# A change to a kernel

A Trainium2 kernel in raw Bass. Each change is traced through the code before it is run; then its result is given, and at the end why.

## The inputs

From the reference program:

~~~python
kernel_name = 'mk_cond_resid_d4_seqx_r4_804f51'
~~~

The reference program's inputs, by name, type and shape:

~~~text
x: float32 [128, 64, 1024]
itok_B_0_15: int32 [128]
itok_B_78_3631: int32 [128]
itok_B_1_7: int32 [128]
itok_B_8_3872: int32 [128]
L0_cond_weights: float32 [16, 64, 64]
L1_cond_log_dt: float32 [64]
L1_cond_C: float32 [64, 64, 2]
L1_cond_log_A_real: float32 [64, 64]
L1_cond_A_imag: float32 [64, 64]
L1_cond_D: float32 [64]
L2_cond_weight: float32 [1024, 1024]
L2_cond_bias: float32 [1024]
L2_cond_lora_a_weights: float32 [8, 16, 1024]
L2_cond_lora_b_weights: float32 [8, 1024, 16]
L2_cond_scaling_factors: float32 [8]
L3_cond_log_dt: float32 [64]
L3_cond_C: float32 [64, 64, 2]
L3_cond_log_A_real: float32 [64, 64]
L3_cond_A_imag: float32 [64, 64]
L3_cond_D: float32 [64]
~~~

## The kernel

This version passes the check below. Parts that the changes do not touch are left out, as marked.

~~~python
import math
from contextlib import ExitStack
import concourse.bass as bass
from concourse import mybir
ALU = mybir.AluOpType
ACT = mybir.ActivationFunctionType
F32 = mybir.dt.float32
F16 = mybir.dt.float16
I32 = mybir.dt.int32
U8 = mybir.dt.uint8
P = 128
B, C, T = 128, 64, 1024
NBLK = T // P
NID, NADAPT, RANK = 16, 8, 16
XS, WS = 32.0, 64.0
FS = XS * WS
PAIRS = B // 2
NXIN = 4
GPAIRS = 4
STEPS = PAIRS // GPAIRS
NXH = 4
NPART = 4
HG = 4
NG = C // HG
TB = 16
CHUNK = TB * TB
NCH = T // CHUNK
TL = TB + 1
CH = 2 * C // NBLK
# ... lines 30 to 43 left out
def build(nc, x, ids0, len1, ids2, len3, w0, ssm1, ssm3, w2, bias2, lora_a, lora_b, lora_s, out):
    with ExitStack() as ctx:
        def sem(name):
            return ctx.enter_context(nc.semaphore(name))
        def sb(name, shape, dt):
            return ctx.enter_context(nc.sbuf_tensor(name, shape, dt))
        x1_dram = nc.dram_tensor("x1_scratch", [NBLK, 2, P, C, B // 2], F32).ap()
# ... lines 51 to 53 left out
        ps = ctx.enter_context(nc.psum_tensor("ps", [P, 8, 512], F32))
# ... lines 55 to 72 left out
        left_k = part_of(gbuf, 26.75, TL / 16)
        kf = part_of(gbuf, 28, 1)
# ... lines 75 to 95 left out
        xq = area(56, 64).rearrange("p (f k d b) -> p f k d b", f=2, k=2, d=C)
# ... lines 97 to 165 left out
        tables_ready = sem("tables_ready")
        k_summed = sem("k_summed")
        k_scaled = sem("k_scaled")
# ... lines 169 to 179 left out
        s0_even_out = sem("s0_even_out")
        s0_odd_out = sem("s0_odd_out")
        x1_kept = sem("x1_kept")
        x1_stored = [[sem(f"x1_stored{k}{part}") for part in range(NPART)] for k in range(2)]
# ... lines 184 to 195 left out
        x1_hi = sem("x1_hi")
        x1_lo = sem("x1_lo")
        g1_turned = sem("g1_turned")
        c1_summed = sem("c1_summed")
        c1_out = sem("c1_out")
# ... lines 201 to 207 left out
        x3_hi = sem("x3_hi")
        s2_out = sem("s2_out")
# ... lines 210 to 215 left out
        tab_stored = [sem(f"tab_stored{r}") for r in range(2)]
# ... lines 217 to 233 left out
        LOT_A, LOT_B, LOT_W = 0, 1, 2
        x_pairs = x.rearrange("(n q) c t -> (q c) n t", q=2)
        def lot_target(n, part):
            if isinstance(n, int) and n == LOT_B:
                return bt[:, part, :].rearrange("p (o j) -> p o j", j=NBLK)
            if isinstance(n, int) and n == LOT_A:
                return at[:, part, :, :]
            return w2t[:, bass.ds(n - LOT_W, 1), part].rearrange("p n k o -> p (n k) o")
        def turned_tiles(n):
            tiles = ps[:, 6:8, :].rearrange("p q (m o) -> p (q m) o", m=4)
# ... lines 244 to 249 stand in the diff
            at0 = NLEFT * LEFT + n * HG * TB
            return tab[r][:, :, at0:at0 + HG * TB].rearrange("p q (r j) -> p q r j", j=TB)
        def four(tile):
            return tile.rearrange("p (q r a) -> p q r a", q=HG, r=HG)
        def made(v, g):
            if v == 0:
                return 2 * g - 1 if isinstance(g, int) and g else (0 if isinstance(g, int) else 2 * g - 1)
            return 2 * NG - 1 if isinstance(g, int) and g == NG - 1 else 2 * g + 2
# ... lines 258 to 262 left out
        def _(sp):
# ... lines 264 to 266 left out
            for quarter in range(4):
                cols = slice(quarter * (C * C // 4), (quarter + 1) * (C * C // 4))
                sp.dma_start(w0n[0:NID, cols], w0.rearrange("i c d -> i (c d)")[:, cols]).then_inc(w0_loaded, 16)
            def load_x(i, l):
                at_least(sp, s0_summed, 2 * STEPS * i + 2 * (l - NXIN + 1))
                sp.dma_start(xin[:, l % NXIN], x_pairs[:, l * GPAIRS:(l + 1) * GPAIRS, bass.ds(2 * P * i, 2 * P)]).then_inc(
                    x_loaded[l % NXIN], 16)
            def store_x1(i, half, part):
                sp.wait_ge(s0_even_out, (2 * i + half + 1) * (STEPS // 2))
                sp.wait_ge(s0_odd_out, (2 * i + half + 1) * (STEPS // 2))
# ... lines 277 to 290 stand in the diff
            def load_g(v, g):
                src = bass.AP(krow_t, (HG * g) * (2 * KROW) + v * (C * 2 * KROW), [[1, P], [2 * KROW, HG], [KROW, 2], [1, CHUNK]])
                sp.dma_start((g1n, g3)[v], src).then_inc((g1_loaded, g3_loaded)[v], 16)
            def load_tab(v, g):
                sp.dma_start(tabs[v], tab_dram[bass.ds(NG * v + g, 1)].rearrange("o p n -> (o p) n")).then_inc(tab_loaded[v], 16)
            def load_x1(g, h, half):
                blocks = slice(half * (NBLK // 2), (half + 1) * (NBLK // 2))
                src = x1_dram.rearrange("k f p d b -> p d (k f) b")[:, bass.ds(HG * g + h, 1),
                                                                    half * NBLK:(half + 1) * NBLK].rearrange("p o k b -> p (o k) b")
# ... lines 300 to 305 left out
            sp.wait_ge(x1_stored[0][NPART - 1], 16 * NBLK // 2)
            sp.wait_ge(tab_stored[0], 16)
            load_tab(0, 0)
            sp.wait_ge(s0_summed, NBLK * STEPS)
# ... lines 310 to 313 left out
            for part in range(NPART):
                store_x1(NBLK // 2 - 1, 1, part)
            sp.wait_ge(krow_stored, 16 + 32 * (NBLK // 2 + 1))
            sp.wait_ge(tab_stored[0], 16 * (NBLK // 4 + 1))
# ... lines 318 to 321 left out
            for part in range(NPART):
                sp.wait_ge(x1_stored[1][part], 16 * NBLK // 2)
# ... lines 324 to 330 left out
            def body(g, more1, more2):
# ... lines 332 to 354 left out
                for h in range(HG):
                    sp.wait_ge(c3_past, HG * g + h + 1)
                    sp.dma_start(out[:, bass.ds(HG * g + h, 1), :].rearrange("b o t -> b (o t)"), outt[:, h]).then_inc(out_stored[h], 16)
                if isinstance(g, int) and g == 0:
                    sp.wait_ge(krow_stored, 16 + 32 * NBLK)
                    for r in range(2):
                        sp.wait_ge(tab_stored[r], 16 * NBLK // 2)
# ... lines 362 to 372 left out
        def _(pool):
# ... lines 374 to 381 left out
            nc.gpsimd.tensor_tensor(twin[:, :], ident[:, 0:C], ident[:, C:2 * C], ALU.add).then_inc(twin_ready, 1)
# ... lines 383 to 393 left out
            def make_tables(v, g):
# ... lines 395 to 415 left out
                decay = tabs[v][:, 0:2 * LEFT].rearrange("p (s h a) -> p h s a", s=2, a=TL)[:, :, :, TB:TL].to_broadcast([P, HG, 2, C])
                eye = twin[:, :].rearrange("p (o s n) -> p o s n", o=1, s=1).to_broadcast([P, HG, 2, C])
# ... lines 418 to 431 left out
            pool.wait_ge(zeros_ready, 2)
            pool.wait_ge(twin_ready, 1)
            for part in range(NPART):
# ... lines 435 to 440 stand in the diff
                past_of(g)
            body(0, True)
            with pool.Fori(1, NG - 1) as g:
# ... lines 444 to 446 left out
        def _(pe):
            pe.wait_ge(w0_ready, 1)
            src = w0n[0:NID, :].rearrange("i (c d) -> i d c", d=C)
            for dgroup in range(8):
                for e in range(8):
                    for q in range(2):
                        mm = nc.tensor.matmul(ps[q * C:(q + 1) * C, dgroup, e * PAIRS:(e + 1) * PAIRS], src[:, 8 * dgroup + e, :],
                                              onehot[:, :].rearrange("i (n q) -> i q n", q=2)[:, q, :], start=True, stop=True)
                mm.then_inc(pick_summed, 1)
            pe.wait_ge(pick_copied, 8)
            def turn_params():
                pe.wait_ge(params_ready, 1)
                nc.tensor.transpose(ps[:, 5, 0:NBLK], biasn[0:NBLK, :], ident[0:NBLK, 0:NBLK])
                for n in range(6):
# ... lines 461 to 473 stand in the diff
                if isinstance(n, int) and n == LOT_A:
                    pe.wait_ge(lrow_loaded[LOT_A], 16)
                elif isinstance(n, int) and n == LOT_B:
                    pe.wait_ge(lora_ready, 1)
                else:
                    pe.wait_ge(w2_ready, n - LOT_W + 1)
                at_least(pe, w2_hi, n)
                at_least(pe, w2_lo, n)
                rows = row_of(n, parity).rearrange("p (m i) -> p m i", m=NBLK)
                for m in range(NBLK):
                    mm = nc.tensor.transpose(ps[:, 6 + m // 4, (m % 4) * P:(m % 4 + 1) * P], rows[:, m], ident[:, :])
                mm.then_inc(w2_turned, 1)
            def stage0(i, first):
                for m in range(2 * STEPS):
                    n = 2 * STEPS * i + m
                    s = m % NXH
                    k, step, odd = m // STEPS, m % STEPS // 2, m % 2
                    blk = 2 * i + k
                    l = m // 2
                    if not odd:
                        pe.wait_ge(x_loaded[l % NXIN], 16 * (STEPS // NXIN * i + l // NXIN + 1))
                    at_least(pe, (s0_even_out, s0_odd_out)[odd], STEPS * i + m // 2 - 1)
                    for j in range(GPAIRS):
                        mm = nc.tensor.matmul(ps[:, s, j * P:(j + 1) * P], xin[:, l % NXIN, j, odd * P:(odd + 1) * P],
                                              pick[:, l * GPAIRS + j, :], start=True, stop=True)
                    mm.then_inc(s0_summed, 1)
                    if not odd:
                        continue
                    if first and k == 0:
                        if step == 1:
                            turn_params()
                        if step == 3:
                            turn_lot(LOT_A)
# ... lines 507 to 520 stand in the diff
                stage0(i, False)
            pe.wait_ge(s0_even_out, NBLK * STEPS // 2)
            pe.wait_ge(s0_odd_out, NBLK * STEPS // 2)
            x_of = ((x1h, x1l), (x3h, x3l))
            g_of = (g1, g3)
            def states(v, g, k):
                bank = ((7, 6, 7), (4, 5, 4))[v][k]
                if k == 0:
                    pe.wait_ge(u_turned[v], 32 * (g + 1))
                    if v == 0:
                        pe.wait_ge(x1_hi, HG * (g + 1))
                        pe.wait_ge(x1_lo, HG * (g + 1))
# ... lines 533 to 542 left out
                for h in range(HG):
                    o = ps[:, bank, h * B:(h + 1) * B]
                    for q, (part, xx) in enumerate([(0, hi), (0, lo), (1, hi)]):
                        for blk in range(2):
                            mm = nc.tensor.matmul(o, ut[v][:, part, 2 * h + blk, :], xx[:, h, 2 * k + blk, :],
                                                  start=(q == 0 and blk == 0), stop=(k == 0 and q == 2 and blk == 1))
                    if k:
                        for q, (part, ss) in enumerate([(0, 0), (0, 1), (1, 0)]):
# ... lines 551 to 562 stand in the diff
                for bank in range(2):
                    for d in range(2):
                        for q, (part, xx) in enumerate([(0, x1h), (0, x1l), (1, x1h)]):
                            o = ps[:, b0 + bank, :].rearrange("p (k b) -> p k b", k=4)
                            m = xx[:, h, 4 * bank:4 * bank + 4, :]
                            if d:
                                o = o.rearrange("p (k two) b -> p k two b", two=2)[:, :, 1, :]
# ... lines 570 to 576 stand in the diff
                    for d in range(2):
                        for q, (part, ss) in enumerate([(0, 0), (0, 1), (1, 0)]):
                            w = vd[0][:, part, h, d, :]
                            last = d == 1 and q == 2
                            if bank == 0:
                                mm = nc.tensor.matmul(ps[:, b0, (2 + d) * B:(3 + d) * B], w, st[0][ss][:, h, 0, :],
                                                      start=False, stop=last)
                            else:
                                o = ps[:, b0 + 1, :].rearrange("p (k two b) -> p k two b", k=2, two=2)[:, :, d, :]
                                mm = nc.tensor.matmul(o, w, st[0][ss][:, h, 1:3, :], start=False, stop=last)
                mm.then_inc(c1_summed, 1)
            def stage2(g):
# ... lines 589 to 591 left out
                for k in range(NBLK):
                    for q, (part, xx) in enumerate(products):
                        mm = nc.tensor.matmul(ps[:, 7, :], at[:, part, k, :], xx[:, :, k, :],
                                              start=(k == 0 and q == 0), stop=(k == NBLK - 1 and q == 2))
                mm.then_inc(low_summed, 1)
                def base(o):
                    if o >= 3:
                        pe.wait_ge(s2_out, NBLK * g + o - 2)
                    for k in range(NBLK):
                        for q, (part, xx) in enumerate(products):
                            nc.tensor.matmul(ps[:, 4 + o % 3, :], w2t[:, o, part, k, :], xx[:, :, k, :],
                                             start=(k == 0 and q == 0), stop=False)
                def delta(o):
# ... lines 605 to 607 left out
                    for q, (part, xx) in enumerate([(0, lowh), (0, lowl), (1, lowh)]):
                        mm = nc.tensor.matmul(ps[:, 4 + o % 3, :], bt[:, part, o * P:(o + 1) * P], xx, start=False, stop=(q == 2))
                    mm.then_inc(s2_summed, 1)
                base(0)
                for o in range(1, NBLK):
                    base(o)
# ... lines 614 to 619 stand in the diff
                    pe.wait_ge(g3_loaded, 16 * (g + 1))
                    pe.wait_ge(x3_hi, NBLK * (g + 1))
                    pe.wait_ge(x3_lo, NBLK * (g + 1))
                if h < 2:
                    pe.wait_ge(c1_out, conv1_sums_read(g, h))
                else:
                    pe.wait_ge(c3_out, HG * g + h - 1)
                for j in range(NBLK):
                    bank, c0 = b0 + j // 4, j % 4 // 2 * CHUNK
                    n, g0 = (CHUNK, 0) if j % 2 == 0 else (P, P)
                    for xx, parts in ((x3h, (0, 1)), (x3l, (0,))):
                        for part in parts:
                            nc.tensor.matmul(ps[:, bank, c0:c0 + n], xx[:, h, j, :], g3[:, h, part, g0:g0 + n],
                                             start=(j % 4 == 0 and xx is x3h and part == 0), stop=False,
                                             skip_group_check=True)
            def far3(g, h):
                b0 = 2 * (h % 2)
                pe.wait_ge(st_hi[1], (NCH - 1) * (g + 1))
                pe.wait_ge(st_lo[1], (NCH - 1) * (g + 1))
                for k in range(NCH - 1):
                    bank, c0 = b0 + (k + 1) // 2, (k + 1) % 2 * CHUNK
                    for ss, parts in ((0, (0, 1)), (1, (0,))):
                        for part in parts:
                            mm = nc.tensor.matmul(ps[:, bank, c0:c0 + CHUNK], st[1][ss][:, h, k, :],
                                                  vd[1][:, part, h, 1:3, :].rearrange("p n t -> p (n t)"), start=False, stop=(ss == 1),
                                                  skip_group_check=True)
                mm.then_inc(c3_summed, 1)
            def conv1_sums_read(g, h):
                if isinstance(g, int) and g == NG - 1:
                    return HG * NG
                return HG * (g + 1) + 3 + h
            near1(0, 0)
            near1(0, 1)
# ... lines 653 to 666 stand in the diff
                    states(0, g + 1, 0)
                    near1(g + 1, 0)
                    states(0, g + 1, 1)
                    near1(g + 1, 1)
# ... lines 671 to 676 left out
                    for h in range(2, HG):
                        near1(g + 1, h)
# ... lines 679 to 697 left out
        def _(act):
# ... lines 699 to 704 left out
            def store_k(c):
                act.wait_ge(k_split, c + 1)
                rows = krow.rearrange("v h s n -> (v h) s n")[bass.ds(c * CH, CH)]
                for part, half in enumerate((kh, kl)):
                    act.dma_start(rows[:, part, 0:CHUNK].rearrange("h (a b) -> a h b", a=TB),
                                  half[0:TB, :].rearrange("a (h b) -> a h b", h=CH)).then_inc(krow_stored, 16)
            def store_tab(c, r):
                act.wait_ge(tables_ready, c + 1)
                act.dma_start(tab_dram[bass.ds(c * HG, HG)].rearrange("q p n -> p q n"), tab[r]).then_inc(tab_stored[r], 16)
            for v in range(2):
# ... lines 715 to 720 left out
                act.dma_start(prm[0:TB, 320 + v * C:320 + (v + 1) * C], dd.rearrange("(o h) -> o h", o=1).to_broadcast([TB, C])).then_inc(ssm_loaded, 16)
# ... lines 722 to 729 left out
            for dgroup in range(8):
                if dgroup == 5:
                    act.wait_ge(angles_ready, 1)
                    nc.scalar.activation(prm[:, 704:832], prm[:, 704:832], ACT.Sin).then_inc(sines_ready, 1)
                    nc.scalar.activation(prm[:, 832:896], prm[:, 512:576], ACT.Tanh, scale=0.5).then_inc(sines_ready, 1)
                act.wait_ge(pick_summed, dgroup + 1)
                for q in range(2):
                    rows = slice(q * C, (q + 1) * C)
                    e = nc.scalar.activation(pick[rows, :, q * C + 8 * dgroup:q * C + 8 * dgroup + 8],
                                             ps[rows, dgroup, :].rearrange("p (e n) -> p n e", e=8), ACT.Copy, scale=FS)
                e.then_inc(pick_copied, 1)
                load_weights(dgroup)
            load_adapters()
            def copy_turned():
# ... lines 744 to 758 stand in the diff
                act.wait_ge(k_summed, c + 1)
                nc.scalar.activation(kf[0:TB, :], ps[0:TB, 4, 0:CH * TB], ACT.Copy, scale=WS).then_inc(k_scaled, 1)
            def lot_hi(n):
                act.wait_ge(w2_turned, n + 1)
                nc.scalar.activation(act_gate, pcol, ACT.Copy)
                nc.scalar.activation(lot_target(n, 0), turned_tiles(n), ACT.Copy,
                                     scale=WS).then_inc(w2_hi, 1)
            def copy_even(i, m):
                half, g = m // STEPS, m % STEPS // 2
                if g == 0:
                    for part in range(NPART):
                        at_least(act, x1_stored[half][part], 16 * i)
                    at_least(act, x1_kept, 2 * i + half - 1)
# ... lines 772 to 777 stand in the diff
                    blk = 2 * i + k
                    if m % 2 == 0:
                        continue
                    if m >= 3:
# ... lines 782 to 787 stand in the diff
                            copy_turned()
                        if step == 4:
                            lot_hi(LOT_A)
# ... lines 791 to 812 stand in the diff
                    act.wait_ge(x1_kept, NBLK)
                else:
                    act.wait_ge(x1_loaded[h], 32 * g)
                nc.scalar.activation(x1h[:, h], x1f[:, h], ACT.Copy, scale=XS / FS).then_inc(x1_hi, 1)
            def x2_split_hi(g, h):
                act.wait_ge(c1_out, HG * g + h + 1)
                nc.scalar.activation(x2h[:, h], x1f[:, h], ACT.Copy, scale=XS / FS).then_inc(x2_hi, 1)
            def table_hi(v, g):
# ... lines 821 to 826 left out
                if v == 1 and isinstance(g, int) and g == 0:
                    act.wait_ge(k_split, NBLK)
                vv = vd[v][:, 0].rearrange("p h n t -> p h (n t)")
                nc.scalar.activation(vv if v == 0 else vv[:, :, ::-1], v32.rearrange("p h n t -> p h (n t)"), ACT.Copy,
                                     scale=WS).then_inc(v_hi, 1)
            def bases_hi(v, g):
                n = made(v, g)
                act.wait_ge(u_made, n + 1)
                if v == 0:
                    if isinstance(g, int) and g == 1:
                        act.wait_ge(u_turned[0], 32)
                    at_least(act, u_turned[1], 32 * (g - 1))
                    at_least(act, c3_summed, HG * (g - 1))
                elif isinstance(g, int) and g == NG - 1:
                    act.wait_ge(u_turned[1], 32 * g)
                    act.wait_ge(c3_summed, HG * g)
                else:
                    act.wait_ge(u_turned[0], 32 * (g + 2))
                nc.scalar.activation(uh.rearrange("p (h t) -> p h t", h=HG)[:, :, ::-1], u32, ACT.Copy, scale=WS).then_inc(u_hi, 1)
            def state_hi(v, g, k):
                n = (NCH - 1) * g + k
                act.wait_ge(st_summed[v], n + 1)
                bank = ((7, 6, 7), (4, 5, 4))[v][k]
# ... lines 850 to 876 stand in the diff
                        bases_hi(0, g + 1)
                    if more1 and o == 2:
                        table_hi(0, g + 1)
                    if o == 4:
                        bases_hi(1, g)
# ... lines 882 to 895 left out
                for h in range(HG):
                    act.wait_ge(c3_summed, HG * g + h + 1)
                    at_least(act, out_stored[h], 16 * g)
                    nc.scalar.activation(outt[:, h].rearrange("p (m c) -> p m c", m=NCH),
                                         ps[:, 2 * (h % 2):2 * (h % 2) + 2, :].rearrange("p n (q c) -> p (n q) c", q=2)[:, :, ::-1],
                                         ACT.Copy, scale=1.0 / FS).then_inc(c3_out, 1)
# ... lines 902 to 909 left out
        def _(dve):
# ... lines 911 to 1014 left out
            ts(d_row[:, :], prm[0:TB, 320:448], 1.0, last_row, ALU.add, ALU.mult).then_inc(params_ready, 1)
# ... lines 1016 to 1029 left out
            def right_angles(c, r, i):
# ... lines 1031 to 1034 left out
                tt(four(angle_r), param(c, 0, TB), right_steps, ALU.mult).then_inc(table_angles, 1)
# ... lines 1036 to 1038 left out
            def adv_angles(c, r):
                table_link(round_off(left_slot(r, 1), four(angle_l), quarter_adv, half_adv[:, 0:1], half_adv[:, 1:2], c, 10), c, 12)
                tt(four(angle_l), param(c, 0, TL), left_steps, ALU.mult).then_inc(table_angles, 1)
            def combine_a(c, r):
                dve.wait_ge(table_sines, c + 1)
                at_least(dve, k_summed, c)
                tt(right_slot(r, 0), right_slot(r, 0), four(angle_r), ALU.mult)
                tt(left_slot(r, 0), left_slot(r, 0), four(angle_l), ALU.mult)
                table_link(tt(right_slot(r, 1), right_slot(r, 1), four(angle_r), ALU.mult), c, 13)
                table_link(tt(left_slot(r, 1), left_slot(r, 1), four(angle_l), ALU.mult), c, 14)
                nc.vector.tensor_copy(four(turn_r)[0:C, :, :, ::-1], right_slot(r, 0)[0:C])
                nc.vector.tensor_copy(four(turn_r)[C:2 * C, :, :, ::-1], right_slot(r, 1)[C:2 * C])
            def combine_b(c, r):
                tmp = four(left_tmp)
                tt(left_slot(r, 2), left_slot(r, 0), param(c, 2, TL), ALU.mult)
                table_link(tt(tmp, left_slot(r, 1), param(c, 3, TL), ALU.mult), c, 15)
                table_link(tt(left_slot(r, 2), left_slot(r, 2), tmp, ALU.add), c, 16)
                tt(left_slot(r, 3), left_slot(r, 1), param(c, 2, TL), ALU.mult)
                table_link(tt(tmp, left_slot(r, 0), param(c, 3, TL), ALU.mult), c, 17)
                table_link(tt(left_slot(r, 3), left_slot(r, 3), tmp, ALU.subtract), c, 18)
                tt(four(left_k)[:, :, :, ::-1], left_slot(r, 0), param(c, 4, TL), ALU.mult)
                table_link(tt(tmp, left_slot(r, 1), param(c, 5, TL), ALU.mult), c, 19)
                tt(four(left_k), four(left_k), tmp[:, :, :, ::-1], ALU.add).then_inc(tables_ready, 1)
            def split_k(c):
                dve.wait_ge(k_scaled, c + 1)
                dve.wait_ge(krow_stored, 32 * c + 16)
                k0 = kf.rearrange("p (h l) -> p h l", h=CH)[0:TB, :, TB - 1]
                tt(k0, k0, d_row[:, bass.ds(c * CH, CH)], ALU.add).then_inc(d_added, 1)
                dve.wait_ge(d_added, c + 1)
                nc.vector.tensor_copy(kh[0:TB, :], kf[0:TB, :]).then_inc(k_hi, 1)
                dve.wait_ge(k_hi, c + 1)
                tt(kl[0:TB, :], kf[0:TB, :], kh[0:TB, :], ALU.subtract).then_inc(k_split, 1)
            def lot_ready(n, parity=None):
                if isinstance(n, int) and n == LOT_W:
                    dve.wait_ge(wrow_loaded, 16 * NBLK)
                dve.wait_ge(w2_turned, n - 1)
                row = row_of(n, parity)
                ts(row, wrow[:, bass.ds(n - LOT_W, 1)].rearrange("p n i -> p (n i)"), 1.0, None, ALU.mult).then_inc(w2_copied, 1)
                dve.wait_ge(w2_copied, n - LOT_W + 1)
                own = row[:, bass.ds((n - LOT_W) * P, P)]
                tt(own, own, ident[:, :], ALU.add).then_inc(w2_ready, 1)
# ... lines 1080 to 1083 left out
            def lot_lo(n):
                dve.wait_ge(w2_hi, n + 1)
                stt(lot_target(n, 1), turned_tiles(n), WS, lot_target(n, 0),
                    ALU.mult, ALU.subtract).then_inc(w2_lo, 1)
            def copy_odd(i, m):
                half, g = m // STEPS, m % STEPS // 2
                if g == 0:
                    for part in range(NPART):
                        at_least(dve, x1_stored[half][part], 16 * i)
                dve.wait_ge(s0_summed, 2 * STEPS * i + m + 1)
                nc.vector.tensor_copy(xq[:, half, 1, :, 2 * GPAIRS * g:2 * GPAIRS * (g + 1)],
                                      ps[:, m % NXH, :].rearrange("p (b d) -> p d b", d=C)).then_inc(s0_odd_out, 1)
            def keep_x1(i, half):
                unit = 2 * i + half
                dve.wait_ge(s0_even_out, (unit + 1) * (STEPS // 2))
                dve.wait_ge(s0_odd_out, (unit + 1) * (STEPS // 2))
                for k in range(2):
                    kept = ts(x1f[:, :, bass.ds(2 * i + k, 1), half * (B // 2):(half + 1) * (B // 2)].rearrange("p h o b -> p (h o) b"),
                              xq[:, half, k, 0:HG, :], 1.0, None, ALU.mult)
                kept.then_inc(x1_kept, 1)
            def turned_bias():
                dve.wait_ge(params_turned, 1)
# ... lines 1106 to 1112 stand in the diff
                    if m >= 3:
                        copy_odd(i, m - 2)
                    elif not first:
                        copy_odd(i - 1, 2 * STEPS - 1)
                    if step == 1 and not (first and k == 0):
                        keep_x1(*((i, 0) if k else (i - 1, 1)))
                    if first and k == 0:
                        if step == 1:
                            turned_bias()
                        if step == 4:
                            lora_rows()
                        if step == 5:
                            lot_lo(LOT_A)
                        if step == 7:
                            lot_lo(LOT_B)
                    else:
                        if step == 0:
                            combine_b(blk - 1, 1 - k)
                        if first and step == 2:
                            lot_ready(LOT_W)
                        if first and step == 4:
                            adapter_scales()
# ... lines 1135 to 1144 stand in the diff
                        right_angles(blk, k, i)
                    if step == 2:
# ... lines 1147 to 1158 stand in the diff
                dve.wait_ge(g1_loaded, 16 * (g + 1))
                at_least(dve, c1_summed, HG * g)
                if isinstance(g, int) and g == 0:
                    dve.wait_ge(s0_summed, NBLK * STEPS)
                nc.vector.tensor_copy(g1.rearrange("p h s t -> p (h s) t")[:, :, ::-1],
                                      g1n.rearrange("p h s t -> p (h s) t")).then_inc(g1_turned, 1)
            def table_lo(v, g):
# ... lines 1166 to 1170 left out
                stt(lo, v32.rearrange("p h n t -> p h (n t)"), WS, hi, ALU.mult, ALU.subtract).then_inc(v_lo, 1)
            def bases_lo(v, g):
                dve.wait_ge(u_hi, made(v, g) + 1)
                lo, hi = [u.rearrange("p (h t) -> p h t", h=HG)[:, :, ::-1] for u in (ul, uh)]
                stt(lo, u32, WS, hi, ALU.mult, ALU.subtract).then_inc(u_lo, 1)
            def state_lo(v, g, k):
                n = (NCH - 1) * g + k
                bank = ((7, 6, 7), (4, 5, 4))[v][k]
                dve.wait_ge(st_hi[v], n + 1)
                stt(st[v][1][:, :, k, :], ps[:, bank, :].rearrange("p (h b) -> p h b", h=HG), XS / FS, st[v][0][:, :, k, :],
                    ALU.mult, ALU.subtract).then_inc(st_lo[v], 1)
            gate = small[:, 40:40 + 2 * HG]
            dve.wait_ge(masks_ready, NBLK + 1)
            def x1_split_lo(g, h):
                dve.wait_ge(x1_hi, HG * g + h + 1)
                stt(x1l[:, h], x1f[:, h], XS / FS, x1h[:, h], ALU.mult, ALU.subtract).then_inc(x1_lo, 1)
# ... lines 1187 to 1210 stand in the diff
                   adapter_scale[:, :].rearrange("p (o b) -> p o b", o=1).to_broadcast([P, HG, B]), ALU.mult).then_inc(low_scaled, 1)
                dve.wait_ge(low_hi, g + 1)
                tt(lowl.rearrange("p (h b) -> p h b", h=HG), lowf, lowh.rearrange("p (h b) -> p h b", h=HG),
# ... lines 1214 to 1219 left out
                for o in range(NBLK):
                    if o >= 2:
                        dve.wait_ge(x3_lo, NBLK * g + o - 1)
                    dve.wait_ge(x3_hi, NBLK * g + o + 1)
                    ts(x3f[:, o % 2], ps[:, 4 + o % 3, :].rearrange("p (h b) -> p h b", h=HG), XS / FS, biasx[:, o:o + 1],
# ... lines 1225 to 1230 stand in the diff
                        bases_lo(0, g + 1)
                    if more1 and o == 2:
                        table_lo(0, g + 1)
# ... lines 1234 to 1240 left out
                if more1:
# ... lines 1242 to 1246 left out
                    take_conv1(g + 1, 0)
                    state_lo(1, g, 2)
                    take_conv1(g + 1, 1)
                    x2_split_lo(g + 1, 0)
                    take_conv1(g + 1, 2)
                    x2_split_lo(g + 1, 1)
                    take_conv1(g + 1, 3)
# ... lines 1254 to 1265 left out
            for part in range(NPART):
                dve.wait_ge(x1_stored[1][part], 16 * NBLK // 2)
# ... lines 1268 to 1295 left out
~~~

## The check

Each version is built for the chip and then run in the instruction-level simulator with its race detector on. The run must end, and the outputs must be finite and agree with the reference within bounds. A version can fail by a data race, a semaphore race, a deadlock, NaN or inf, wrong values, a read of memory that it has not written, or a refusal by the build. The simulator fills memory that was never written with NaN and refuses most reads of bytes that still belong to an earlier tile.

## Change 1, to the kernel above

~~~diff
--- before.py
+++ after.py
@@ -244,6 +244,8 @@
             return tiles.rearrange("p m o -> p o m") if isinstance(n, int) and n == LOT_B else tiles
         def row_of(n, parity=None):
             return lrow[n % 2 if parity is None else parity]
+        def conv1_bank(g, h):
+            return (0, 2, 4, 0)[h] if isinstance(g, int) and g == 0 else 2 * (h % 2)
         def left_slot(r, n):
             return tab[r][:, :, n * LEFT:(n + 1) * LEFT].rearrange("p q (r a) -> p q r a", a=TL)
         def right_slot(r, n):
@@ -277,14 +279,10 @@
                 k, d0, d1 = part // 2, max(HG, part % 2 * (C // 2)), (part % 2 + 1) * (C // 2)
                 sp.dma_start(x1_dram[bass.ds(2 * i + k, 1), half, :, d0:d1, :].rearrange("o p d b -> (o p) (d b)"),
                              xq[:, half, k, d0:d1].rearrange("p d b -> p (d b)")).then_inc(x1_stored[half][part], 16)
-            STORE_AT = {6: 0, 7: 1, 8: 2, 9: 3}
             def stage0(i, first):
                 for m in range(2 * STEPS):
-                    k, step = m // STEPS, m % STEPS
                     if m % 2 == 0:
                         load_x(i, m // 2)
-                    if step in STORE_AT and not (first and k == 0):
-                        store_x1(*((i, 0) if k else (i - 1, 1)), STORE_AT[step])
             stage0(0, True)
             with sp.Fori(1, NBLK // 2) as i:
                 stage0(i, False)
@@ -435,6 +433,8 @@
                 pool.wait_ge(x1_stored[0][part], 16 * NBLK // 2)
             make_tables(0, 0)
             def body(g, more1):
+                if isinstance(g, int) and g == 0:
+                    pool.wait_ge(tables_ready, NBLK)
                 if more1:
                     make_tables(0, g + 1)
                 make_tables(1, g)
@@ -461,13 +461,13 @@
                     o = ps[:, 4, n * P:(n + 1) * P] if n < 4 else ps[:, 5, (n - 3) * P:(n - 2) * P]
                     mm = nc.tensor.transpose(o, param_block(n), ident[:, :])
                 mm.then_inc(params_turned, 1)
-            def sum_k(c):
+            def sum_k(c, bank=4):
                 pe.wait_ge(tables_ready, c + 1)
                 if isinstance(c, int) and c == 0:
                     pe.wait_ge(turned_copied, 1)
                 at_least(pe, k_scaled, c)
                 for h in range(CH):
-                    mm = nc.tensor.matmul(ps[0:TB, 4, h * TB:(h + 1) * TB], left_k[:, h * TL + 1:h * TL + TL],
+                    mm = nc.tensor.matmul(ps[0:TB, bank, h * TB:(h + 1) * TB], left_k[:, h * TL + 1:h * TL + TL],
                                           turn_r[:, h * TB:(h + 1) * TB], start=True, stop=True)
                 mm.then_inc(k_summed, 1)
             def turn_lot(n, parity=None):
@@ -507,14 +507,16 @@
                         if step == 5:
                             turn_lot(LOT_B)
                     else:
-                        if step == 1:
+                        if step == 2:
                             sum_k(blk - 1)
                         if first and step == 3:
                             turn_lot(LOT_W)
                         if first and step == 6:
                             turn_lot(LOT_W + 1)
-                        if not first and step == 5:
-                            turn_lot(blk + LOT_W, k)
+                        if not first and k == 0 and step == 3:
+                            turn_lot(blk + LOT_W, 0)
+                        if not first and k == 0 and step == 7:
+                            turn_lot(blk + LOT_W + 1, 1)
             pe.wait_ge(iota_done, 5)
             stage0(0, True)
             with pe.Fori(1, NBLK // 2) as i:
@@ -551,12 +553,19 @@
                             mm = nc.tensor.matmul(o, vd[v][:, part, h, (2, 0)[v], :], st[v][ss][:, h, k - 1, :], start=False, stop=(q == 2))
                 mm.then_inc(st_summed[v], 1)
             def near1(g, h):
-                b0 = 2 * (h % 2)
+                b0 = conv1_bank(g, h)
+                early = isinstance(g, int) and g == 0
                 if h == 0:
                     pe.wait_ge(g1_turned, g + 1)
-                    pe.wait_ge(x1_hi, HG * (g + 1))
-                    pe.wait_ge(x1_lo, HG * (g + 1))
-                if h < 2:
+                if early or h == 0:
+                    pe.wait_ge(x1_hi, HG * g + h + 1 if early else HG * (g + 1))
+                    pe.wait_ge(x1_lo, HG * g + h + 1 if early else HG * (g + 1))
+                if early:
+                    if h == 2:
+                        pe.wait_ge(k_scaled, NBLK - 1)
+                    if h == 3:
+                        pe.wait_ge(c1_out, 1)
+                elif h < 2:
                     at_least(pe, c3_out, HG * (g - 1))
                 else:
                     pe.wait_ge(c1_out, HG * g + h - 1)
@@ -570,7 +579,7 @@
                                 m = m.rearrange("p (k two) b -> p k two b", two=2)[:, :, 0, :]
                             nc.tensor.matmul(o, g1[:, h, part, d * P:(d + 1) * P], m, start=(d == 0 and q == 0), stop=False)
             def far1(g, h):
-                b0 = 2 * (h % 2)
+                b0 = conv1_bank(g, h)
                 pe.wait_ge(st_hi[0], (NCH - 1) * (g + 1))
                 pe.wait_ge(st_lo[0], (NCH - 1) * (g + 1))
                 for bank in range(2):
@@ -614,6 +623,10 @@
                     if o == 1:
                         delta(0)
                     delta(o)
+                    if isinstance(g, int) and g == 0 and o == 1:
+                        sum_k(NBLK - 1, 3)
+                if isinstance(g, int) and g == 0:
+                    pe.wait_ge(k_scaled, NBLK)
             def near3(g, h):
                 b0 = 2 * (h % 2)
                 if h == 0:
@@ -653,14 +666,13 @@
             pe.wait_ge(w2_hi, LOT_W + NBLK)
             pe.wait_ge(w2_lo, LOT_W + NBLK)
             states(0, 0, 0)
+            near1(0, 2)
             states(0, 0, 1)
             states(0, 0, 2)
             for h in range(HG):
-                if h >= 2:
+                if h == 3:
                     near1(0, h)
                 far1(0, h)
-            sum_k(NBLK - 1)
-            pe.wait_ge(k_scaled, NBLK)
             def body(g, more1):
                 stage2(g)
                 if more1:
@@ -744,15 +756,15 @@
                 act.wait_ge(params_turned, 1)
                 nc.scalar.activation(turned[:, 0:4, :].rearrange("p n r -> p (n r)"), ps[:, 4, :], ACT.Copy).then_inc(turned_copied, 1)
             def chunk_sines(c, r, step):
-                if step == 2:
+                if step == 3:
                     act.wait_ge(table_angles, 2 * c + 1)
                     nc.scalar.activation(right_slot(r, 0), right_slot(r, 0), ACT.Sin, bias=phase_cos, scale=-TURN)
                     nc.scalar.activation(right_slot(r, 1), right_slot(r, 1), ACT.Sin, scale=-TURN)
-                if step == 4:
+                if step == 5:
                     act.wait_ge(table_angles, 2 * c + 2)
                     nc.scalar.activation(left_slot(r, 0), left_slot(r, 0), ACT.Sin, bias=phase_own, scale=-TURN)
                     nc.scalar.activation(left_slot(r, 1), left_slot(r, 1), ACT.Sin, bias=phase_adv, scale=-TURN)
-                if step == 5:
+                if step == 6:
                     nc.scalar.activation(angle_r, angle_r, ACT.Exp)
                     nc.scalar.activation(angle_l, angle_l, ACT.Exp).then_inc(table_sines, 1)
             def scale_k(c):
@@ -772,6 +784,12 @@
                 act.wait_ge(s0_summed, 2 * STEPS * i + m + 1)
                 nc.scalar.activation(xq[:, half, 0, :, 2 * GPAIRS * g:2 * GPAIRS * (g + 1)],
                                      ps[:, m % NXH, :].rearrange("p (b d) -> p d b", d=C), ACT.Copy).then_inc(s0_even_out, 1)
+            def store_x1(i, half, part):
+                act.wait_ge(s0_even_out, (2 * i + half + 1) * (STEPS // 2))
+                act.wait_ge(s0_odd_out, (2 * i + half + 1) * (STEPS // 2))
+                k, d0, d1 = part // 2, max(HG, part % 2 * (C // 2)), (part % 2 + 1) * (C // 2)
+                act.dma_start(x1_dram[bass.ds(2 * i + k, 1), half, :, d0:d1, :].rearrange("o p d b -> (o p) (d b)"),
+                              xq[:, half, k, d0:d1].rearrange("p d b -> p (d b)")).then_inc(x1_stored[half][part], 16)
             def stage0(i, first):
                 for m in range(2 * STEPS):
                     k, step = m // STEPS, m % STEPS // 2
@@ -782,6 +800,8 @@
                         copy_even(i, m - 3)
                     elif not first:
                         copy_even(i - 1, 2 * STEPS - 2)
+                    if 1 <= step < 1 + NPART and not (first and k == 0):
+                        store_x1(*((i, 0) if k else (i - 1, 1)), step - 1)
                     if first and k == 0:
                         load_scale(step)
                         if step == 1:
@@ -791,22 +811,25 @@
                         if step == 6:
                             lot_hi(LOT_B)
                     else:
-                        if step == 1:
+                        if step == 2:
                             store_tab(blk - 1, 1 - k)
-                        if step == 2:
+                        if step == 3:
                             scale_k(blk - 1)
                         if first and step == 4:
                             lot_hi(LOT_W)
                         if first and step == 7:
                             lot_hi(LOT_W + 1)
-                        if not first and step == 6:
+                        if not first and k == 0 and step == 4:
                             lot_hi(blk + LOT_W)
+                        if not first and k == 1 and step == 0:
+                            lot_hi(blk - 1 + LOT_W + 1)
                         if step == 7:
                             store_k(blk - 1)
                     chunk_sines(blk, k, step)
             stage0(0, True)
-            with act.Fori(1, NBLK // 2) as i:
+            with act.Fori(1, NBLK // 2 - 1) as i:
                 stage0(i, False)
+            stage0(NBLK // 2 - 1, False)
             copy_even(NBLK // 2 - 1, 2 * STEPS - 2)
             def x1_split_hi(g, h):
                 if isinstance(g, int) and g == 0:
@@ -850,27 +873,31 @@
                 nc.scalar.activation(st[v][0][:, :, k, :], ps[:, bank, :].rearrange("p (h b) -> p h b", h=HG), ACT.Copy,
                                      scale=XS / FS).then_inc(st_hi[v], 1)
             for h in range(HG):
+                if h == 2:
+                    bases_hi(0, 0)
                 x1_split_hi(0, h)
-            bases_hi(0, 0)
             table_hi(0, 0)
             act.wait_ge(tab_stored[0], 16 * NBLK // 2)
             for k in range(NCH - 1):
                 state_hi(0, 0, k)
-            store_tab(NBLK - 1, 1)
             for h in range(HG):
                 x2_split_hi(0, h)
-            scale_k(NBLK - 1)
-            store_k(NBLK - 1)
-            act.wait_ge(tab_stored[1], 16 * NBLK // 2)
+            store_tab(NBLK - 1, 1)
             def body(g, more1, more2):
                 act.wait_ge(low_scaled, g + 1)
                 nc.scalar.activation(lowh.rearrange("p (h b) -> p h b", h=HG), lowf, ACT.Copy).then_inc(low_hi, 1)
+                if isinstance(g, int) and g == 0:
+                    act.wait_ge(tab_stored[1], 16 * NBLK // 2)
                 for h in range(HG):
                     at_least(act, x3_turned[h], 32 * g)
                 for o in range(NBLK):
                     act.wait_ge(s2_summed, NBLK * g + o + 1)
                     nc.scalar.activation(x3h[:, :, o, :], ps[:, 4 + o % 3, :].rearrange("p (h b) -> p h b", h=HG), ACT.Identity,
                                          bias=biasx[:, o:o + 1], scale=XS / FS).then_inc(x3_hi, 1)
+                    if isinstance(g, int) and g == 0 and o == 1:
+                        scale_k(NBLK - 1)
+                    if isinstance(g, int) and g == 0 and o == 2:
+                        store_k(NBLK - 1)
                     if isinstance(g, int) and g == 0 and o >= HG:
                         x1_split_hi(1, o - HG)
                     if more1 and o == 1:
@@ -1106,7 +1133,7 @@
                 ts(biasx[:, :], ps[:, 5, 0:NBLK], XS, None, ALU.mult)
                 ts(turned[:, 4:6, :].rearrange("p n r -> p (n r)"), ps[:, 5, P:3 * P], 1.0, None, ALU.mult)
                 dve.wait_ge(turned_copied, 1)
-            def stage0(i, first):
+            def stage0(i, first, last=False):
                 for m in range(1, 2 * STEPS, 2):
                     k, step = m // STEPS, m % STEPS // 2
                     blk = 2 * i + k
@@ -1135,10 +1162,14 @@
                         if first and step == 5:
                             lot_lo(LOT_W)
                             lot_ready(LOT_W + 1)
-                        if not first and step == 4:
-                            lot_ready(blk + LOT_W, k)
-                        if not first and step == 7:
+                        if not first and k == 0 and step == 2:
+                            lot_ready(blk + LOT_W, 0)
+                        if not first and k == 0 and step == 5:
                             lot_lo(blk + LOT_W)
+                        if not first and k == 0 and step == 6:
+                            lot_ready(blk + LOT_W + 1, 1)
+                        if not first and k == 1 and step == 1:
+                            lot_lo(blk - 1 + LOT_W + 1)
                         if step == 5:
                             split_k(blk - 1)
                     if step == 1:
@@ -1147,12 +1178,13 @@
                         left_angles(blk, k)
                     if step == 3:
                         adv_angles(blk, k)
-                    if step == 6:
+                    if step == 7 and not (last and k == 1):
                         combine_a(blk, k)
             stage0(0, True)
             lot_lo(LOT_W + 1)
-            with dve.Fori(1, NBLK // 2) as i:
+            with dve.Fori(1, NBLK // 2 - 1) as i:
                 stage0(i, False)
+            stage0(NBLK // 2 - 1, False, True)
             copy_odd(NBLK // 2 - 1, 2 * STEPS - 1)
             keep_x1(NBLK // 2 - 1, 1)
             def turn_g1(g):
@@ -1187,24 +1219,28 @@
             def take_conv1(g, h):
                 dve.wait_ge(c1_summed, HG * g + h + 1)
                 nc.vector.memset(gate[:, h:h + 1], 0.0)
-                b0 = 2 * (h % 2)
+                b0 = conv1_bank(g, h)
                 nc.vector.copy_predicated(x1f[:, h].rearrange("p k b -> p (k b)"), mask1[:, :, :].rearrange("p k b -> p (k b)"),
                                           ps[:, b0:b0 + 2, :].rearrange("p n c -> p (n c)")).then_inc(c1_out, 1)
             def x2_split_lo(g, h):
                 dve.wait_ge(x2_hi, HG * g + h + 1)
                 stt(x2l[:, h], x1f[:, h], XS / FS, x2h[:, h], ALU.mult, ALU.subtract).then_inc(x2_lo, 1)
-            for h in range(HG):
-                x1_split_lo(0, h)
+            x1_split_lo(0, 0)
             turn_g1(0)
+            x1_split_lo(0, 1)
             bases_lo(0, 0)
+            x1_split_lo(0, 2)
+            x1_split_lo(0, 3)
             table_lo(0, 0)
-            combine_b(NBLK - 1, 1)
             for k in range(NCH - 1):
                 state_lo(0, 0, k)
-            for h in range(HG):
+            take_conv1(0, 0)
+            for h in range(1, HG):
                 take_conv1(0, h)
-                x2_split_lo(0, h)
-            split_k(NBLK - 1)
+                x2_split_lo(0, h - 1)
+            x2_split_lo(0, HG - 1)
+            combine_a(NBLK - 1, 1)
+            combine_b(NBLK - 1, 1)
             def body(g, more1, more2):
                 dve.wait_ge(low_summed, g + 1)
                 tt(lowf, ps[:, 7, :].rearrange("p (h b) -> p h b", h=HG),
@@ -1225,6 +1261,8 @@
                        ALU.mult, ALU.add).then_inc(s2_out, 1)
                     if o:
                         lo3(o - 1)
+                    if isinstance(g, int) and g == 0 and o == 1:
+                        split_k(NBLK - 1)
                     if isinstance(g, int) and g == 0 and o >= HG:
                         x1_split_lo(1, o - HG)
                     if more1 and o == 1:
~~~

### Trace

1. The hunks in order:
   - New `conv1_bank`: banks 0, 2, 4, 0 for g=0, else `2 * (h % 2)`.
   - SP stage 0 loses its `store_x1` calls, though the tail calls stay.
   - Pool waits `tables_ready` NBLK in body 0.
   - `sum_k` gains `bank=4`; its calls move to step 2, and lot turns move.
   - `near1`/`far1` use `conv1_bank` with new waits.
   - `stage2` calls `sum_k(NBLK - 1, 3)` after o=1 and waits `k_scaled` NBLK after the loop. `near1(0, 2)` goes between states 0 and 1.
   - ACT: sine steps shift by one, `store_x1` is added, the loop's last trip is peeled, and `store_tab`, `scale_k`, `store_k` for c=7 move.
   - DVE: lots move, `combine_a` goes to step 7 and is skipped for c=7, the tail is reordered, and `split_k(NBLK - 1)` goes into body 0 at o=1.

2. ACT `store_x1`: does it wait on something behind itself? Unit (0,0) is stored at i=0, k=1, steps 1 to 4, so from m=19. It needs `s0_even_out` and `s0_odd_out` at 8. ACT `copy_even(i, m-3)` at m=17 handled m=14, and DVE at m=17 handled m=15. Both counts are reachable. The next writer of half 0 is `copy_even(1, 0)`, at m=3 of i=1, which needs `x1_stored[0][part]` 16. Those stores were issued earlier. For half 1, stores of (0,1) go out at i=1 steps 1 to 4 and `copy_even(1, 16)` comes at m=19. DVE's `copy_odd` waits the same semaphores. The last unit is still stored by SP. No cycle and no overwrite here.

3. Table pipeline, chunk c=3: ACT finishes `table_sines` 4 at step 6, and `combine_a` waits `table_sines` c+1 at step 7. `combine_b` runs at the next step 0, `sum_k(3)` at step 2, `scale_k` at step 3 and `split_k` at step 5. `combine_a(4)` rewrites `turn_r` only after `at_least(dve, k_summed, 4)`. The order is intact. For c=7, `combine_a` and `combine_b` run after the x2 splits, and `store_tab(7, 1)` waits `tables_ready` 8. Pool waits 8 only after `make_tables(0, 0)`, so DVE's table split is not held by it. Closed.

4. Lots at i=1: `lot_ready(4, 0)` at DVE step 2, turn at PE step 3, hi at ACT step 4, lo at DVE step 5. Then `lot_ready(5, 1)` at step 6, turn at step 7, hi at k=1 step 0 and lo at k=1 step 1. `turn_lot(5)` waits `w2_hi` and `w2_lo` 5, both met by lot 4. Indices reach 9 at i=3, matching LOT_W + NBLK = 10 waits. This closes by counts.

5. Conv1 prologue: `near1(0, 2)` writes banks 4 and 5. Could bank 4 still hold an unread k sum? `pe.wait_ge(k_scaled, NBLK - 1)` covers sums 0 to 6, and sum 7 has not been issued. States for v=0 use banks 7, 6, 7. `near1(0, 3)` reuses banks 0 and 1, and `c1_out` 1 is `take_conv1(0, 0)` done. PE issues `far1(0, 0)` before that, so DVE can reach it. `take_conv1` reads the bank from the same helper. No fault there.

6. `x1_hi` and `x1_lo`: `near1(0, 1)` needs 2 of each. DVE gives `x1_lo` 2 after `turn_g1(0)`. `bases_hi(0, 0)` on ACT needs only `u_made` 1 for g=0, besides its first two splits. `bases_lo` then needs `u_hi`. None waits on PE's later work.

7. `sum_k(NBLK - 1, 3)`: bank 3 was last used by conv1 head 1 and read by `take_conv1(0, 1)`. The wait at the head of `stage2` is left out, but `low_summed` must rest on x2, split after c1_out. The open question is who reads bank 3. The matmuls write `ps[0:TB, bank, h * TB:(h + 1) * TB]` with bank=3. The reader is `scale_k(c)`, whose printed body is `act.wait_ge(k_summed, c + 1)` and then `nc.scalar.activation(kf[0:TB, :], ps[0:TB, 4, 0:CH * TB], ...)`. No hunk touches those lines. The diff shows `def scale_k(c):` only as trailing context, and the next hunk starts well after it. The new call is `scale_k(NBLK - 1)` with no bank. ACT therefore reads bank 4, partitions 0 to 15, columns 0 to 255, and nobody reads the sum in bank 3.

8. What bank 4 holds then: `base(o)` writes `ps[:, 4 + o % 3, :]`. At g=0 PE issues base(0) to bank 4, base(1) to bank 5, delta(0), delta(1), the k sum to bank 3, base(2) to bank 6, delta(2), then base(3) to bank 4. Before base(3) the only printed wait is `pe.wait_ge(s2_out, NBLK * g + o - 2)`, that is `s2_out` >= 1. DVE raises `s2_out` to 1 after its o=0 read, which needs `x3_hi` 1. ACT's read in `scale_k(7)` comes after `x3_hi` 2 and increments `k_scaled` to 8.

9. Does anything make base(3) wait for that read? `k_scaled` 8 is awaited by PE only after the whole o loop. DVE waits for it in `split_k` after `s2_out` 2, too late for `s2_out` 1. Lines 605 to 607 in `delta` are left out; the printed low path feeds them, and `low_hi` precedes the o loop on ACT. Base(3)'s start matmul to bank 4, all partitions and columns 0 to 511, is unordered with the ACT read of partitions 0 to 15, columns 0 to 255. The Trainium skill's PSUM page says a TensorE write and a ScalarE access on one bank and quadrant at once raise a collision. In time, base(2)'s 24 matmuls of 512 columns may let the read finish first, yet no semaphore enforces it.

10. Values: even with a lucky schedule, `kf` for c=7 gets the stage 2 output of o=0 times WS, not the kernel row. `split_k(7)` adds d_row, and `store_k(7)` sends it to krow. Conv3 filters for the last 16 channels (CH=16, c=7) would be wrong.

11. Remaining: `split_k(NBLK - 1)` at o=1 on DVE needs `krow_stored` 32*7+16, given by the seven earlier stores. `store_k(7)` at ACT o=2 needs `k_split` 8, which DVE gives after its o=1 read. PE reaches o=2 without it. No deadlock.

12. Weighing: the bank mismatch is certain. It shows as an unordered read and write of bank 4 during stage 2 of group 0, and as wrong filter rows later. The race comes while the run is in progress, before outputs are compared, so a race report is expected first, with wrong values as the alternative if the detector lets the pair through.

Verdict before the run: it fails with a data race (chance of passing: 3 in 100).

### Result

The version failed with a data race.

~~~text
PsumBankConflict: PSUM bank conflict (core 0): Activation READ(ps) and the earlier DVE READ(ps) both use PSUM bank 4, partitions 0-31, and nothing orders them: the earlier instruction is DVE instruction #519 and engine Activation is only synchronized with DVE instructions through #518.
Prior Instruction I-5663 : DVE TensorScalarPtr wait:S[x3_hi]>=1 out=[dt.float32@arena_set+3072:[[30720, 128], [1, 512]]] in=[dt.float32@ps_set+2048:[[4096, 128], [1, 512]], 0.015625, dt.float32@biasx_set:[[8, 128], [1, 1]]] op0=AluOpType.mult reverse0=False op1=AluOpType.add reverse1=False apply_transpose=False is_tensor_scalar_addr=False is_scalar_tensor_tensor=False is_tensor_tensor_scan=False negate_second_output=False  update:S[s2_out]++1
Current Instruction I-4204 : ACT Activation wait:S[k_summed]>=8 out=[dt.float32@gbuf_set+7168:[[10240, 16], [1, 256]]] in=[dt.float32@ps_set+2048:[[4096, 16], [1, 256]], 0, 64, 0] func=ActivationFunctionType.Copy  update:S[k_scaled]++1
~~~

## Trying a fix

Step 7 found it: sum 7 goes to bank 3, `scale_k(NBLK - 1)` reads bank 4. I-4204 is that read; I-5663 is DVE's bank 4 read at o=0 that raises `s2_out` to 1. The reader needs the writer's bank 3, which `near1` leaves alone until `k_scaled` 8.

~~~diff
--- before.py
+++ after.py
@@ -768,7 +768,7 @@
                     nc.scalar.activation(angle_r, angle_r, ACT.Exp)
                     nc.scalar.activation(angle_l, angle_l, ACT.Exp).then_inc(table_sines, 1)
-            def scale_k(c):
+            def scale_k(c, bank=4):
                 act.wait_ge(k_summed, c + 1)
-                nc.scalar.activation(kf[0:TB, :], ps[0:TB, 4, 0:CH * TB], ACT.Copy, scale=WS).then_inc(k_scaled, 1)
+                nc.scalar.activation(kf[0:TB, :], ps[0:TB, bank, 0:CH * TB], ACT.Copy, scale=WS).then_inc(k_scaled, 1)
             def lot_hi(n):
                 act.wait_ge(w2_turned, n + 1)
@@ -896,5 +896,5 @@
                                          bias=biasx[:, o:o + 1], scale=XS / FS).then_inc(x3_hi, 1)
                     if isinstance(g, int) and g == 0 and o == 1:
-                        scale_k(NBLK - 1)
+                        scale_k(NBLK - 1, 3)
                     if isinstance(g, int) and g == 0 and o == 2:
                         store_k(NBLK - 1)
~~~

ACT reads the sum where PE writes it. Its `k_summed` 8 wait orders the write, `x2_split_hi(0, 1)` already waited `c1_out` 2 for DVE's earlier read of bank 3, and PE waits `k_scaled` 8 before group 1 reuses it. No semaphore count changes. The remaining risk is a later fault the early stop hid, such as shared space of `kf` in `gbuf`, whose full layout is not printed; that is a small risk. Chance of passing: 90 in 100.

The patched version passed the check.

The pass confirms that reading bank 3 removes the conflict and that the sum of chunk 7 reaches `kf` well enough for the outputs to agree; the patched version was not run on a chip. It cures the fault: it adds no wait and gives up no part of the change. The risk named for `kf` in `gbuf` did not show. No other printed call of `sum_k` passes a bank.

## Why change 1 failed

The deciding rule is in the message and on the Trainium skill's PSUM page: two engines on one bank and quadrant need an order between them, even when both only read.

Before the change, `sum_k(NBLK - 1)` and `pe.wait_ge(k_scaled, NBLK)` stood ahead of `body`, so ACT had finished its bank 4 read before stage 2 wrote there. The change moved both into `stage2`, and that wait now follows the loop over o.

The fault is real on a chip. The PSUM page records errors and wrong data for overlapping ScalarE and VectorE reads, and even without overlap `kf` receives stage 2 data.

The trace in hindsight. The verdict was right. Step 7 decided it. Steps 8 and 9 followed a real but different pair, `base(3)` against the ACT read. The message names the DVE read of o=0, which step 8 mentions only as the source of `s2_out` 1.

Step 11 is false in "given by the seven earlier stores": seven stores give 7 * 32 = 224, while `krow_stored` must reach 240. The other 16 come from an increment not printed. Step 9 names the left-out lines of `delta` and infers from the printed low path what feeds them. Its 24 matmuls rest on three `products`, whose definition is left out but which the printed `q == 2` in the stop condition implies.

The `base(3)` race and the wrong filter rows of step 10 are gone in the patched version. Their own failure was not run. Its pass bears out the no-deadlock finding of step 11.

To carry over. When a producer call gains a PSUM bank argument, check that its reader on the other engine indexes the same bank. If it does not, the reader takes other data. List also the accesses by other engines, reads included, to the same quadrants of the bank still named, and look for an order between each of them and the reader; that order may run through a third engine.
